# A change to a kernel

A Trainium2 kernel in Tile for eight cores. Each change is traced through the code before it is run; then its result is given, and at the end why.

## The inputs

From the reference program:

~~~python
kernel_name = 'mk_prb_d1_jaxref_r2_944f6e'
~~~

The reference program's inputs, by name, type and shape, before any split over the cores:

~~~text
L0_attn_u: bfloat16 [4, 4096, 512]
L0_attn_W_in: bfloat16 [2288, 512]
L0_attn_dt_bias: bfloat16 [32]
L0_attn_B_bias: bfloat16 [32, 64]
L0_attn_C_bias: bfloat16 [32, 64]
L0_attn_Bn_w: bfloat16 [64]
L0_attn_Cn_w: bfloat16 [64]
L0_attn_D: bfloat16 [32]
L0_attn_W_out: bfloat16 [512, 1024]
L0_ffn_Win: bfloat16 [512, 64]
L0_ffn_bin_: bfloat16 [64]
L0_ffn_W1: bfloat16 [64, 16]
L0_ffn_b1: bfloat16 [64, 16]
L0_ffn_W2: bfloat16 [64, 16]
L0_ffn_b2: bfloat16 [64]
L0_ffn_Wout: bfloat16 [64, 512]
L0_ffn_bout: bfloat16 [512]
~~~

## The kernel

This version passes the check below.

~~~python
import numpy as np
from concourse import mybir, bass
from concourse.libnrt import (
    TRN2_NUM_CORES_PER_NODE,
    PhysicalAddress,
    get_dma_mask_from_physical,
    logical_to_physical_core_id,
)
NODE = TRN2_NUM_CORES_PER_NODE
BF = mybir.dt.bfloat16
F32 = mybir.dt.float32
ALU = mybir.AluOpType
ACTF = mybir.ActivationFunctionType
AX = mybir.AxisListType
E = mybir.EngineType
NT = 16
GRP = 4
P1 = ["eye2", "eye16", "tri", "ldc"]
SHIP = [2, 2, 2, 2, 2, 2, 2, 1, 1]
EPS = 1e-5
TWO_PI = 2.0 * np.pi
def input_shard_spec():
    return {"L0_attn_u": (("core_a", "core_b"), "hbm", None)}
def _consts():
    import ml_dtypes
    bf = ml_dtypes.bfloat16
    r = np.arange(128)
    same = (r[:, None] // 64) == (r[None, :] // 64)
    f = np.zeros((128, 5, 128), np.float32)
    f[:, 0] = (r[:, None] <= r[None, :]) & same
    f[:, 1] = (r[:, None] > r[None, :]) & same
    f[:, 2] = r[:, None] > r[None, :]
    f[:, 3] = r[:, None] < 64
    f[:, 4] = r[:, None] >= 64
    par = np.zeros((128, 8), np.float32)
    par[:, 1::2] = 1.0
    b = {}
    b["eye"] = np.eye(128)
    b["eye2"] = (r[:, None] % 64) == np.arange(64)[None]
    b["eye16"] = (r[:, None] % 16) == np.arange(16)[None]
    sel = np.zeros((128, 8, 128))
    for k in range(64):
        hh = k % 32
        sel[k::64, hh // 4, (hh % 4) * 32 : (hh % 4) * 32 + 32] = 1
    b["sel"] = sel.reshape(128, 1024)
    rdc = np.zeros((128, 8, 64))
    for k in range(16):
        rdc[k, k % 8, :] = 1
    rdc[64:128] = np.where(np.arange(64)[None, :] >= np.arange(64)[:, None], 0.0, -30000.0)[:, None, :]
    rdc = np.concatenate([rdc, rdc], 2).reshape(128, 1024).astype(bf)
    ldc = np.zeros((128, 64))
    ldc[16:32] = 1
    ldc[64:128] = np.eye(64)
    b["ldc"] = ldc
    b["tri"] = f.reshape(128, 640)
    f = np.eye(32, dtype=np.float32)
    offs, cols, o = {}, [], 0
    for k in P1 + [k for k in b if k not in P1]:
        v = b[k]
        offs[k] = (o, v.shape[1])
        o += v.shape[1]
        cols.append(v.astype(np.float32))
    n1 = sum(b[k].shape[1] for k in P1)
    b1, b2 = np.concatenate(cols[: len(P1)], 1), np.concatenate(cols[len(P1) :], 1)
    return f, par, rdc, b1.astype(bf), b2.astype(bf), offs, n1
def kernel(tc, ins, outs):
    nc = tc.nc
    out = outs[0]
    p = {k.replace("L0_", ""): v for k, v in ins.items()}
    u = p["attn_u"][0]
    recv = nc.dram_tensor("recv_buf", [8, NT, 128, 512], BF)
    bd = [nc.dram_tensor(f"bd{i}", [4, 16, 8, 128], BF) for i in range(2)]
    ccd = nc.dram_tensor("ccd", [128, 16, 2048], BF)
    zd = nc.dram_tensor("zd", [128, 8, 2048], BF)
    cf_np, par_np, rd_np, c1_np, cb_np, offs, n1 = _consts()
    c1_d = nc.inline_tensor(c1_np, name="kc_ph1")
    rd_d = nc.inline_tensor(rd_np, name="kc_rd")
    cf_d = nc.inline_tensor(cf_np, name="kc_f32")
    par_d = nc.inline_tensor(par_np, name="kc_par")
    cb_d = nc.inline_tensor(cb_np, name="kc_bf16")
    V, S, G, T = nc.vector, nc.scalar, nc.gpsimd, nc.tensor
    def bc(ap, axis, shape):
        return ap.unsqueeze(axis).to_broadcast(shape)
    from contextlib import ExitStack
    with ExitStack() as st:
        P = st.enter_context(tc.sbuf_pool(name="persist", bufs=1))
        PS = st.enter_context(tc.psum_pool(name="ps", bufs=1))
        def bank(dtype=F32, shape=(128, 512), tag="bw", bufs=4):
            return PS.tile(list(shape), dtype, name=tag, tag=tag, bufs=bufs)
        nbk = [0]
        def bank1(dtype=F32, shape=(128, 512)):
            tag, bufs = (("bw", 4), ("bs", 2), ("bw", 4), ("by", 2))[nbk[0] % 4]
            nbk[0] += 1
            return PS.tile(list(shape), dtype, name=tag, tag=tag, bufs=bufs)
        cb = P.tile([128, cb_np.shape[1]], BF, name="cb")
        ub = P.tile([128, NT, 512], BF, name="ub")
        uf = u.rearrange("(n p) d -> p n d", p=128)
        nc.sync.dma_start(out=ub[:, 0:4], in_=uf[:, 0:4])
        nc.scalar.dma_start(out=cb[:], in_=cb_d[:])
        def C(name):
            o, n = offs[name]
            return c1b[:, o : o + n] if name in P1 else cb[:, o - n1 : o - n1 + n]
        pm = P.tile([128, 1], F32, name="pm")
        X = P.tile([128, NT, 1024], BF, name="X")
        WoT = P.tile([128, 8, 512], BF, name="WoT")
        WF = P.tile([65, 512], BF, name="WF")
        gT = P.tile([65, 2048], BF, name="gT")
        Btok = P.tile([128, NT, 128], BF, name="Btok")
        FB = P.tile([128, 4, 2048], BF, name="FB")
        Bfr, Bfc, Cfr, Cfc = (FB[:, k, :] for k in range(4))
        LD = P.tile([128, 4, 2048], BF, name="LD")
        CT = P.tile([128, 2048], BF, name="CT")
        TH = P.tile([128, 16, 128], BF, name="TH")
        Deye = P.tile([128, 32, 64], BF, name="Deye")
        s1 = P.tile([128, 16], F32, name="s1")
        s2 = P.tile([128, 16], F32, name="s2")
        wst = P.tile([128, NT, 32], F32, name="wst")
        dall = P.tile([128, 2 * NT, 16], F32, name="dall")
        srecv = P.tile([128, 1024], BF, name="srecv")
        s1x = ExitStack()
        A0 = s1x.enter_context(tc.sbuf_pool(name="ph1", bufs=1, reuse_waits="tile"))
        c1b = A0.tile([128, n1], BF, name="c1b")
        nc.scalar.dma_start(out=c1b[:], in_=c1_d[:])
        xnT = A0.tile([128, 4, 2048], BF, name="xnT")
        WTs = A0.tile([128, 4, 240], BF, name="WTs")
        Wf = A0.tile([128, 4, 2, 64], BF, name="Wf")
        w1b = A0.tile([128, 3, 8], BF, name="w1b")
        bsm = A0.tile([128, 2], BF, name="bsm")
        bia = A0.tile([32, 2, 64], BF, name="bia")
        hvn = A0.tile([128, 2, 32], BF, name="hvn")
        hv = A0.tile([128, 2, 32], BF, name="hv")
        bw = A0.tile([128, 2, 64], BF, name="bw")
        cf = A0.tile([32, 32], F32, name="cf")
        s1a = ExitStack()
        A = s1a.enter_context(tc.sbuf_pool(name="ph1a", bufs=1, reuse_waits="tile"))
        W = p["attn_W_in"]
        w16 = A.tile([128, 2, 512], BF, name="wn", tag="wn", bufs=2)
        nc.scalar.dma_start(out=w16[:, 0, :], in_=W[2048:2176])
        nc.scalar.dma_start(out=w16[0:112, 1, :], in_=W[2176:2288])
        nc.sync.dma_start(out=ub[:, 4:8], in_=uf[:, 4:8])
        wnat = X[:, 8:16, :].rearrange("q a (b d) -> q (a b) d", d=512)
        nc.scalar.dma_start(out=wnat[:, 0:8], in_=W[1024:2048].rearrange("(m q) d -> q m d", q=128))
        nc.sync.dma_start(out=ub[:, 8:12], in_=uf[:, 8:12])
        nc.sync.dma_start(out=ub[:, 12:16], in_=uf[:, 12:16])
        wo = X[:, 4:8, :]
        nc.scalar.dma_start(out=wo, in_=p["attn_W_out"].rearrange("(n q) i -> q n i", q=128))
        nc.scalar.dma_start(out=wnat[:, 8:16], in_=W[0:1024].rearrange("(m q) d -> q m d", q=128))
        nc.scalar.dma_start(out=cf[:], in_=cf_d[:])
        for k, nm in enumerate(("attn_dt_bias", "attn_D")):
            nc.scalar.dma_start(out=hvn[:, k, :], in_=p[nm][:].unsqueeze(0).to_broadcast([128, 32]))
        def wtrans(WT, base, jj):
            for e in range(2):
                tp = bank1(BF, (128, 4, 128))
                for k in range(4):
                    T.transpose(tp[:, k, :], wnat[:, base + jj * 2 + e, k * 128 : (k + 1) * 128], C("eye"))
                o = (e * 4 + jj) * 128
                (S.copy if e else V.tensor_copy)(WT[:, :, o : o + 128], tp[:])
        S.preload_act_table_set("natural_log_exp_and_others")
        def ln_group(g):
            mv = A.tile([128, 4, 2], F32, name="mv", tag="mv", bufs=2)
            for i in range(4):
                stt = A.tile([128, 6], F32, name="stt", tag="stt", bufs=4)
                V.bn_stats(stt[:], ub[:, g * 4 + i, :])
                V.bn_aggr(mv[:, i, :], stt[:])
            rs = A.tile([128, 4], F32, name="rs", tag="rs", bufs=2)
            V.tensor_scalar(rs[:], mv[:, :, 1], EPS, None, ALU.add)
            S.activation(rs[:], rs[:], ACTF.Ln)
            S.activation(rs[:], rs[:], ACTF.Exp, scale=-0.5)
            for i in range(4):
                n = g * 4 + i
                xn = A.tile([128, 512], BF, name="xn", tag="xn", bufs=2)
                V.tensor_scalar(
                    xn[:], ub[:, n, :], mv[:, i, 0:1], rs[:, i : i + 1], ALU.subtract, ALU.mult
                )
                tp = bank1(BF, (128, 4, 128))
                for k in range(4):
                    T.transpose(tp[:, k, :], xn[:, k * 128 : (k + 1) * 128], C("eye"))
                S.copy(xnT[:, :, n * 128 : (n + 1) * 128], tp[:])
        BCr = A.tile([128, NT, 2, 64], F32, name="BCr", tag="BCr")
        sp = A.tile([128, NT, 64], F32, name="sp")
        tr = A.tile([128, NT, 32], F32, name="tr", tag="tr")
        an = A.tile([128, NT, 16], F32, name="an")
        def small_proj(n2):
            ps = bank1(F32, (128, 2, 240))
            for h in range(2):
                n = n2 * 2 + h
                for k in range(4):
                    T.matmul(
                        ps[:, h, :], xnT[:, k, n * 128 : (n + 1) * 128], WTs[:, k, :],
                        start=(k == 0), stop=(k == 3),
                    )
            sl = slice(n2 * 2, n2 * 2 + 2)
            S.copy(BCr[:, sl].rearrange("q a b c -> q a (b c)"), ps[:, :, 0:128])
            V.tensor_tensor(
                sp[:, sl, 0:32], ps[:, :, 128:160], bc(hv[:, 0, :], 1, [128, 2, 32]), ALU.add
            )
            V.tensor_copy(sp[:, sl, 32:64], ps[:, :, 160:192])
            V.tensor_copy(tr[:, sl], ps[:, :, 192:224])
            V.tensor_copy(an[:, sl], ps[:, :, 224:240])
        def xproj(n):
            for q in range(2):
                ps = bank1()
                for k in range(4):
                    T.matmul(
                        ps[:], xnT[:, k, n * 128 : (n + 1) * 128], WT[:, k, q * 512 : (q + 1) * 512],
                        start=(k == 0), stop=(k == 3),
                    )
                S.copy(X[:, n, q * 512 : (q + 1) * 512], ps[:])
        WT = P.tile([128, 4, 1024], BF, name="WT", tag="WT", bufs=2)
        ln_group(0)
        tp = bank1(BF, (128, 4, 128))
        for k in range(4):
            T.transpose(tp[:, k, :], w16[:, 0, k * 128 : (k + 1) * 128], C("eye"))
        S.copy(WTs[:, :, 0:128], tp[:])
        tp = bank1(BF, (128, 4, 128))
        for k in range(4):
            T.transpose(tp[:, k, 0:112], w16[0:112, 1, k * 128 : (k + 1) * 128], C("eye")[0:112, 0:112])
        for g in range(3):
            for e in range(2):
                o = 128 + g * 32 + e * 16
                S.copy(
                    WTs[:, :, o : o + 16].rearrange("q k (jj r) -> q k jj r", jj=4),
                    tp[:, :, g * 32 : g * 32 + 32].rearrange("q k (jj e r) -> q k jj e r", jj=4, e=2)[
                        :, :, :, e, :
                    ],
                )
        S.copy(WTs[:, :, 224:240], tp[:, :, 96:112])
        for e in range(2):
            S.copy(
                hv[:, :, e * 16 : e * 16 + 16].rearrange("q k (jj r) -> q k jj r", jj=4),
                hvn[:].rearrange("q k (jj e r) -> q k jj e r", jj=4, e=2)[:, :, :, e, :],
            )
        wtrans(WT, 0, 0)
        wtrans(WT, 0, 1)
        ln_group(1)
        small_proj(0)
        small_proj(1)
        wtrans(WT, 0, 2)
        wtrans(WT, 0, 3)
        ln_group(2)
        small_proj(2)
        small_proj(3)
        xproj(0)
        ln_group(3)
        for n in range(8):
            jn = 2 * (n % 4) + n // 4
            tp = bank1(BF, (128, 4, 128))
            for k in range(4):
                T.transpose(tp[:, k, :], wo[:, k, jn * 128 : (jn + 1) * 128], C("eye"))
            (V.tensor_copy if n % 2 else S.copy)(WoT[:, n, :], tp[:].rearrange("q a b -> q (a b)"))
            if n == 1:
                small_proj(4)
                small_proj(5)
        xproj(1)
        small_proj(6)
        small_proj(7)
        for k, nm in enumerate(("attn_C_bias", "attn_B_bias")):
            nc.scalar.dma_start(out=bia[:, k, :], in_=p[nm][:])
        nc.scalar.dma_start(out=bw[:, 0, :], in_=p["attn_Bn_w"][:].unsqueeze(0).to_broadcast([128, 64]))
        nc.scalar.dma_start(out=bw[:, 1, :], in_=p["attn_Cn_w"][:].unsqueeze(0).to_broadcast([128, 64]))
        VV = A.tile([32, 4, 2, 4, 16], BF, name="VV", tag="tn")
        g1, g2 = bia[:, 0, 0:16], bia[:, 0, 16:32]
        b1, b2 = bia[:, 1, 0:16], bia[:, 1, 16:32]
        pr = A.tile([32, 4, 16], F32, name="pr")
        prod = {}
        for i, (nm, x0, x1) in enumerate(
            (("b1g1", b1, g1), ("b2g2", b2, g2), ("b1g2", b1, g2), ("b2g1", b2, g1))
        ):
            G.tensor_tensor(pr[:, i, :], x0, x1, ALU.mult)
            prod[nm] = pr[:, i, :]
        G.memset(VV[:], 0.0)
        d = 0
        G.memset(VV[:, 0, d, 0, :], 1.0)
        G.memset(VV[:, 1, d, 1, :], 1.0)
        def neg(o, i):
            G.tensor_scalar(o, i, -1.0, None, ALU.mult)
        G.tensor_copy(VV[:, 0, d, 2, :], g1)
        neg(VV[:, 0, d, 3, :], g2)
        G.tensor_copy(VV[:, 1, d, 2, :], g2)
        G.tensor_copy(VV[:, 1, d, 3, :], g1)
        G.tensor_copy(VV[:, 2, d, 0, :], b1)
        G.tensor_copy(VV[:, 2, d, 1, :], b2)
        G.tensor_tensor(VV[:, 2, d, 2, :], prod["b1g1"], prod["b2g2"], ALU.add)
        G.tensor_tensor(VV[:, 2, d, 3, :], prod["b2g1"], prod["b1g2"], ALU.subtract)
        neg(VV[:, 3, d, 0, :], b2)
        G.tensor_copy(VV[:, 3, d, 1, :], b1)
        G.tensor_tensor(VV[:, 3, d, 2, :], prod["b1g2"], prod["b2g1"], ALU.subtract)
        G.tensor_tensor(VV[:, 3, d, 3, :], prod["b1g1"], prod["b2g2"], ALU.add)
        G.tensor_copy(VV[:, :, 1], VV[:, :, 0])
        ss = A.tile([32, 2, 2, 2, 32], F32, name="ss", tag="kk")
        ge, be = bia[:, 0, 32:64], bia[:, 1, 32:64]
        for e in range(2):
            G.memset(ss[:, 0, e, 0, :], 1.0)
            G.tensor_copy(ss[:, 1, e, 0, :], ge)
            G.tensor_copy(ss[:, 0, e, 1, :], be)
            G.tensor_tensor(ss[:, 1, e, 1, :], be, ge, ALU.mult)
        tpv = bank1(BF, (128, 4, 32))
        for c in range(4):
            T.transpose(tpv[:, c, :], VV[:, c].rearrange("h d r i -> h (d r i)"), C("eye")[0:32, 0:32])
        Vt = A.tile([128, 4, 32], BF, name="Vt")
        for e in range(2):
            V.tensor_copy(
                Vt[:, :, e * 16 : e * 16 + 16].rearrange("q c (jj r) -> q c jj r", jj=4),
                tpv[:].rearrange("q c (jj e r) -> q c jj e r", jj=4, e=2)[:, :, :, e, :],
            )
        for e in range(2):
            for c in range(4):
                o = e * 64 + c * 16
                V.tensor_tensor(
                    TH[:, :, o : o + 16], bc(Vt[:, c, e * 16 : e * 16 + 16], 2, [128, 16, 16]),
                    bc(C("eye16"), 1, [128, 16, 16]), ALU.mult,
                )
        for k, dst in enumerate((s1, s2)):
            tq = bank1(F32, (128, 32))
            T.transpose(tq[:], ss[:, k].rearrange("h e b n -> h (e b n)"), cf[:])
            for e in range(2):
                V.tensor_copy(
                    dst[e * 64 : e * 64 + 64, :].rearrange("q (jj r) -> q jj r", jj=4),
                    tq[e * 64 : e * 64 + 64, :].rearrange("q (jj e r) -> q jj e r", jj=4, e=2)[:, :, e, :],
                )
        zero = A.tile([128, 1024], BF, name="zero", tag="xa", bufs=2)
        G.memset(zero[:], 0.0)
        for b in bd:
            nc.scalar.dma_start(
                out=b[:].rearrange("q k h t -> (q k) (h t)"), in_=zero[0:64, :]
            )
        for k in range(4):
            G.tensor_copy(
                LD[:, k, :].rearrange("q (c s) -> q c s", s=64), bc(C("ldc"), 1, [128, 32, 64])
            )
        G.tensor_tensor(
            Deye[:], bc(C("eye2"), 1, [128, 32, 64]), bc(hv[:, 1, :], 2, [128, 32, 64]), ALU.mult
        )
        t1 = A.tile([128, NT, 64], F32, name="t1", tag="t1")
        V.scalar_tensor_tensor(t1[:], sp[:], -1.0, sp[:], ALU.mult, ALU.min)
        S.activation(t1[:], t1[:], ACTF.Exp)
        S.activation(t1[:], t1[:], ACTF.Ln, bias=1.0)
        V.tensor_scalar(tr[:], tr[:], -80.0, None, ALU.max)
        S.activation(tr[:], tr[:], ACTF.Exp, scale=-1.0)
        S.activation(tr[:], tr[:], ACTF.Ln, bias=1.0)
        S.activation(tr[:], tr[:], ACTF.Exp, scale=-1.0)
        xproj(2)
        xproj(3)
        V.scalar_tensor_tensor(sp[:], sp[:], 0.0, t1[:], ALU.max, ALU.add)
        dt = sp[:, :, 0:32]
        Am = t1[:, :, 0:32]
        V.tensor_scalar(Am, sp[:, :, 32:64], -1.0, -1e-4, ALU.mult, ALU.min)
        gg = A.tile([128, NT, 32], F32, name="gg")
        la = A.tile([128, NT, 32], F32, name="la", tag="la")
        V.tensor_tensor(la[:], Am, dt, ALU.mult)
        S.activation(la[:], la[:], ACTF.Exp)
        V.tensor_scalar(gg[:], tr[:], -0.5, 1.0, ALU.mult, ALU.add)
        xproj(4)
        xproj(5)
        V.tensor_tensor(la[:], la[:], gg[:], ALU.mult)
        V.scalar_tensor_tensor(la[:], tr[:], 0.5, la[:], ALU.mult, ALU.add)
        V.tensor_scalar(la[:], la[:], 1e-18, None, ALU.max)
        S.activation(la[:], la[:], ACTF.Ln)
        lw = gg
        V.tensor_tensor(lw[:], gg[:], dt, ALU.mult)
        V.tensor_scalar(lw[:], lw[:], 1e-18, None, ALU.max)
        S.activation(lw[:], lw[:], ACTF.Ln)
        for n in range(6, 11):
            xproj(n)
        lah = A.tile([128, 2, NT, 32], BF, name="lah", tag="lah")
        V.tensor_copy(lah[:, 0], la[:])
        V.tensor_tensor(lah[:, 1], la[:], lah[:, 0], ALU.subtract)
        def triang(k):
            ps = bank1(F32, (128, NT, 32))
            for h in range(2):
                T.matmul(
                    ps[:].rearrange("q a b -> q (a b)"), C("tri")[:, k * 128 : k * 128 + 128],
                    lah[:, h].rearrange("q a b -> q (a b)"), start=(h == 0), stop=(h == 1),
                )
            return ps
        run = sp[:, :, 0:32]
        t128 = sp[:, :, 32:64]
        ps_a, ps_b = triang(3), triang(4)
        V.tensor_copy(t128, ps_a[:])
        for e in range(2):
            sl = slice(e * 64, e * 64 + 64)
            dv = dall[sl].rearrange("q (n x) k -> q n x k", x=2)
            S.activation(dv[:, :, 0, :], ps_a[sl, :, e * 16 : e * 16 + 16], ACTF.Exp)
            S.activation(dv[:, :, 1, :], ps_b[sl, :, e * 16 : e * 16 + 16], ACTF.Exp)
        V.tensor_tensor(t128, t128, ps_b[:], ALU.add)
        ps_r, ps_x = triang(2), triang(1)
        WTz = P.tile([128, 4, 1024], BF, name="WT", tag="WT", bufs=2)
        for jj in range(4):
            wtrans(WTz, 8, jj)
        V.memset(run[:, NT - 1, :], 0.0)
        for n in range(NT - 2, -1, -1):
            V.tensor_tensor(run[:, n, :], run[:, n + 1, :], t128[:, n + 1, :], ALU.add)
        V.tensor_tensor(run, run, ps_r[:], ALU.add)
        V.tensor_tensor(run, run, lw[:], ALU.add)
        wall = t1[:, :, 0:32]
        exp_a = S.activation(wall, run, ACTF.Exp)
        V.tensor_tensor(wst[:], ps_x[:], lw[:], ALU.add)
        exp_b = S.activation(wst[:], wst[:], ACTF.Exp)
        ms = A.tile([128, NT, 2], F32, name="ms")
        for h in range(2):
            sq = A.tile([128, NT // 2, 2, 64], F32, name="sq", tag="sq")
            S.activation(sq[:], BCr[:, h * 8 : h * 8 + 8], ACTF.Square)
            V.tensor_reduce(ms[:, h * 8 : h * 8 + 8], sq[:], AX.X, ALU.add)
            xproj(11 + h)
        V.tensor_scalar(ms[:], ms[:], 1.0 / 64, EPS, ALU.mult, ALU.add)
        S.activation(ms[:], ms[:], ACTF.Ln)
        last_exp = S.activation(ms[:], ms[:], ACTF.Exp, scale=-0.5)
        trig = A.tile([128, NT, 2, 16], F32, name="trig")
        kk = A.tile([128, NT, 2, 16], F32, name="kk", tag="kk")
        V.tensor_copy(trig[:, :, 0, :], an[:])
        V.tensor_scalar(trig[:, :, 1, :], an[:], float(np.pi / 2), None, ALU.add)
        V.tensor_scalar(kk[:], trig[:], float(1.0 / TWO_PI), 12582912.0, ALU.mult, ALU.add)
        V.tensor_scalar(kk[:], kk[:], -12582912.0, -6.28125, ALU.add, ALU.mult)
        V.tensor_tensor(trig[:], trig[:], kk[:], ALU.add)
        V.tensor_scalar(kk[:], kk[:], float((TWO_PI - 6.28125) / 6.28125), None, ALU.mult)
        V.tensor_tensor(trig[:], trig[:], kk[:], ALU.add)
        V.tensor_scalar(trig[:], trig[:], 3.1415925, -3.1415925, ALU.min, ALU.max)
        with tc.issue_after(last_exp.ins), tc.issue_after(exp_a.ins), tc.issue_after(exp_b.ins):
            S.preload_act_table_set("silu_and_others")
            S.activation(trig[:], trig[:], ACTF.Sin)
        V.tensor_tensor(BCr[:], BCr[:], bc(ms[:], 3, [128, NT, 2, 64]), ALU.mult)
        G.tensor_tensor(BCr[:], BCr[:], bc(bw[:], 1, [128, NT, 2, 64]), ALU.mult)
        tok = A.tile([128, NT, 2, 64], BF, name="tok", tag="sq")
        sh = [128, NT, 2, 16]
        cosb, sinb = bc(trig[:, :, 1, :], 2, sh), bc(trig[:, :, 0, :], 2, sh)
        v1, v2 = BCr[:, :, :, 0:16], BCr[:, :, :, 16:32]
        tm = kk
        tn = A.tile([128, NT, 2, 16], F32, name="tn", tag="tn")
        V.tensor_tensor(tn[:], v1, cosb, ALU.mult)
        V.tensor_tensor(tm[:], v2, sinb, ALU.mult)
        V.tensor_tensor(tok[:, :, :, 0:16], tn[:], tm[:], ALU.subtract)
        V.tensor_tensor(tn[:], v1, sinb, ALU.mult)
        V.tensor_tensor(tm[:], v2, cosb, ALU.mult)
        V.tensor_tensor(tok[:, :, :, 16:32], tn[:], tm[:], ALU.add)
        V.tensor_copy(tok[:, :, :, 32:48], cosb)
        V.tensor_copy(tok[:, :, :, 48:64], sinb)
        V.tensor_copy(Btok[:, :, 0:64], tok[:, :, 0, :])
        V.tensor_copy(Btok[:, :, 64:96], BCr[:, :, 0, 32:64])
        V.memset(Btok[:, :, 96:128], 1.0)
        cc2 = A.tile([128, NT, 2, 32], BF, name="cc2")
        for h in range(2):
            V.tensor_copy(cc2[:, :, h, :], BCr[:, :, 1, 32:64])
        for n in range(13, 16):
            xproj(n)
        ps_c = triang(0)
        cum = t128
        V.tensor_copy(cum, ps_c[:])
        vS = lw
        V.tensor_tensor(vS[:], lw[:], cum, ALU.subtract)
        hl = A.tile([128, NT, 2, 2, 32], BF, name="hl")
        hv4 = hl[:, :, 0].rearrange("p n a b -> p n (a b)").rearrange("p n (q a h) -> p n q a h", q=4, a=2)
        vS4 = vS[:].rearrange("p n (q h) -> p n q h", q=4)
        for n in range(0, NT, 8):
            V.tensor_copy(hv4[:, n : n + 8, :, 0, :], vS4[:, n : n + 8])
            V.tensor_tensor(
                hv4[:, n : n + 8, :, 1, :], vS4[:, n : n + 8], hv4[:, n : n + 8, :, 0, :], ALU.subtract
            )
        V.tensor_copy(hl[:, :, 1, 0, :], cum)
        V.tensor_tensor(hl[:, :, 1, 1, :], cum, hl[:, :, 1, 0, :], ALU.subtract)
        sf = [bank(tag="bs", bufs=2), bank(tag="bs", bufs=2)]
        for n in range(NT):
            xa = A.tile([128, 1024], BF, name="xa", tag="xa", bufs=2)
            V.tensor_tensor(
                xa[:].rearrange("q (h p) -> q h p", p=32),
                X[:, n, :].rearrange("q (h p) -> q h p", p=32),
                bc(wall[:, n, :], 2, [128, 32, 32]), ALU.mult,
            )
            for rc in range(2):
                for e in range(2):
                    T.matmul(
                        sf[rc][e * 64 : e * 64 + 64, :], Btok[:, n, rc * 64 : rc * 64 + 64],
                        xa[:, e * 512 : e * 512 + 512], start=(n == 0), stop=(n == NT - 1),
                    )
            sl = slice(n * 128, (n + 1) * 128)
            tp = bank(BF, (128, 5, 128))
            for d in range(2):
                ds_ = slice(d * 64, d * 64 + 64)
                for k, src in enumerate(
                    (Btok[:, n, 0:64], Btok[:, n, 64:128], tok[:, n, 1, :], cc2[:, n].rearrange("q a b -> q (a b)"))
                ):
                    T.transpose(tp[ds_, k, :], src, C("eye"))
            T.transpose(tp[:, 4, :], hl[:, n].rearrange("p c a b -> p (c a b)"), C("eye"))
            S.copy(FB[:, :, sl], tp[:, 0:4, :])
            S.copy(CT[:, sl], tp[:, 4, :])
        for k in range(4):
            nc.sync.dma_start(out=LD[0:16, k, :], in_=CT[k * 16 : k * 16 + 16, :])
        nc.sync.dma_start(out=CT[0:64, :], in_=CT[64:128, :])
        sfin = A.tile([128, 1024], BF, name="sfin", tag="xa", bufs=2)
        for rc in range(2):
            S.copy(sfin[:, rc * 512 : rc * 512 + 512], sf[rc][:])
        pid = nc.sync.partition_id()
        nc.sync.dma_start(out=pm[:], in_=par_d[:, bass.ds(pid, 1)])
        for d in range(2):
            nc.scalar.dma_start(
                out=Wf[:, :, d, :], in_=p["ffn_Win"].rearrange("(k q) m -> q k m", q=128)
            )
        for k, nm in enumerate(("ffn_W1", "ffn_b1", "ffn_W2")):
            for half in range(2):
                nc.scalar.dma_start(
                    out=w1b[half * 64 : half * 64 + 64, k, :], in_=p[nm][:, half * 8 : half * 8 + 8]
                )
        for half in range(2):
            nc.scalar.dma_start(
                out=bsm[half * 64 : half * 64 + 64, 0:1], in_=p["ffn_bin_"][:].unsqueeze(1)
            )
            nc.scalar.dma_start(
                out=bsm[half * 64 : half * 64 + 64, 1:2], in_=p["ffn_b2"][:].unsqueeze(1)
            )
        nc.scalar.dma_start(out=WF[0:64, :], in_=p["ffn_Wout"][:])
        nc.scalar.dma_start(out=WF[64:65, :], in_=p["ffn_bout"][:].unsqueeze(0))
        zt_tags = ["tr", "la", "lah"]
        def zpair(g, j):
            tsl = slice(g * 512, (g + 1) * 512)
            tag = zt_tags.pop(0)
            zt_tags.append(tag)
            zt = A.tile([128, 2, 512], BF, name="zt", tag=tag)
            for h in range(2):
                ps = bank()
                for k in range(4):
                    T.matmul(
                        ps[:], WTz[:, k, (j + h) * 128 : (j + h + 1) * 128], xnT[:, k, tsl],
                        start=(k == 0), stop=(k == 3),
                    )
                S.activation(zt[:, h, :], ps[:], ACTF.Silu)
            nc.sync.dma_start(out=zd[:, j : j + 2, tsl], in_=zt[:])
        for g in range(1):
            for j in range(0, 8, 2):
                zpair(g, j)
        def cfeat(k, tag):
            m = 2 if tag == "BCr" else 1
            ct = A.tile([128, m, 2048], BF, name="ct", tag=tag)
            for h in range(m):
                V.tensor_scalar(
                    ct[:, h, :], Cfc, s1[:, k + h : k + h + 1], s2[:, k + h : k + h + 1], ALU.mult, ALU.add
                )
            nc.gpsimd.dma_start(out=ccd[:, k : k + m, :], in_=ct[:])
        cc = st.enter_context(
            tc.collective(
                replica_groups=[list(range(8))], shared_outs=[recv[:], srecv[:]], sems=len(SHIP) + 1
            )
        )
        for arm in tc.SwitchCoreId([E.Pool], n=4 * NODE):
            r = arm.logical % 8
            ph = logical_to_physical_core_id(arm.logical - r + (r ^ 1), arm.node_id_4, trn_type="TRN2")
            pa = PhysicalAddress.from_phys(ph)
            mask = get_dma_mask_from_physical(arm.pa.phys, ph)
            cc.remote_dma(
                srecv[:], sfin[:], remote_sem=cc.sems[len(SHIP)], pid=pa.pnc, routing_id=pa.rid,
                dma_engine_mask=mask,
            )
        for k in range(0, 16, 4):
            cfeat(k, "BCr")
            cfeat(k + 2, "sq")
            cfeat(k + 3, "t1")
        for j in range(0, 8, 2):
            zpair(1, j)
        w1f = A.tile([128, 3, 8], F32, name="w1f")
        V.tensor_copy(w1f[:], w1b[:])
        nb1 = A.tile([128, 8], F32, name="nb1")
        V.tensor_scalar(nb1[:], w1f[:, 1, :], -1.0, None, ALU.mult)
        bsf = A.tile([128, 2], F32, name="bsf")
        V.tensor_copy(bsf[:], bsm[:])
        W2d = A.tile([128, 8, 64], BF, name="W2d", tag="kk")
        V.tensor_tensor(
            W2d[:], bc(C("eye2"), 1, [128, 8, 64]), bc(w1b[:, 2, :], 2, [128, 8, 64]), ALU.mult
        )
        gp = bank1(F32, (128, 1))
        gc = A.tile([128, 1], F32, name="gc")
        for h in range(2):
            hs = slice(h * 64, h * 64 + 64)
            for k in range(8):
                T.matmul(gp[hs], W2d[:, k, :], w1b[:, 1, k : k + 1], start=(k == 0), stop=(k == 7))
        V.tensor_tensor(gc[:], gp[:], bsf[:, 1:2], ALU.add)
        G.memset(gT[64:65, :], 1.0)
        for g2 in range(2):
            sd = A.tile([128, 2, 512], BF, name="sd", tag="tn")
            for h in range(2):
                tsl = slice((g2 * 2 + h) * 512, (g2 * 2 + h + 1) * 512)
                ps = bank()
                for k in range(4):
                    T.matmul(
                        ps[:], Wf[:, k].rearrange("q a m -> q (a m)"), xnT[:, k, tsl],
                        start=(k == 0), stop=(k == 3),
                    )
                S.activation(sd[:, h, :], ps[:], ACTF.Identity, bias=bsf[:, 0:1])
            pg = bank(F32, tag="by", bufs=2)
            for k in range(8):
                rl = A.tile([128, 2, 512], BF, name="rl", tag="xa", bufs=2)
                V.tensor_scalar(
                    rl[:], sd[:], w1f[:, 0, k : k + 1], nb1[:, k : k + 1], ALU.mult, ALU.max
                )
                for h in range(2):
                    T.matmul(
                        pg[h * 64 : h * 64 + 64], W2d[:, k, :], rl[:, h, :], start=(k == 0), stop=(k == 7)
                    )
            for h in range(2):
                tsl = slice((g2 * 2 + h) * 512, (g2 * 2 + h + 1) * 512)
                S.activation(
                    gT[0:64, tsl], pg[h * 64 : h * 64 + 64], ACTF.Identity, bias=gc[h * 64 : h * 64 + 64]
                )
            for j in range(0, 8, 2):
                zpair(2 + g2, j)
        s1a.close()
        s1x.close()
        B2 = st.enter_context(tc.sbuf_pool(name="ph2", bufs=1, reuse_waits="tile"))
        S.preload_act_table_set("exp_and_others")
        RD = []
        for i in range(2):
            RD.append(P.tile([128, 4, 8, 128], BF, name="RD", tag="WT", bufs=2))
            for k in range(4):
                (nc.sync if k % 2 else nc.scalar).dma_start(
                    out=RD[i][:, k].rearrange("q h t -> q (h t)"), in_=rd_d[:]
                )
        outv = out.rearrange("b (h n p) d -> (b h) n p d", h=2, p=128)
        cc.wait_inc(cc.sems[len(SHIP)], 16, acquire=[srecv[:]])
        Sst = []
        for rc in range(2):
            t = B2.tile([128, 16, 32], BF, name="Sst", tag=f"Sst{rc}", bufs=4)
            V.tensor_scalar(
                t[:].rearrange("q k p -> q (k p)"), srecv[:, rc * 512 : rc * 512 + 512], pm[:, 0:1], None, ALU.mult
            )
            Sst.append(t)
        def rank0_phys(arm):
            base = arm.logical - arm.logical % 8
            return logical_to_physical_core_id(base, arm.node_id_4, trn_type="TRN2")
        def arrivals(arm, p0, cnt):
            base = arm.logical - arm.logical % 8
            n = 0
            for r in range(1, 8):
                ph = logical_to_physical_core_id(base + r, arm.node_id_4, trn_type="TRN2")
                n += cnt * bin(get_dma_mask_from_physical(ph, p0)).count("1")
            return n
        starts = [sum(SHIP[:i]) for i in range(len(SHIP) + 1)]
        def ship(g):
            for arm in tc.SwitchCoreId([E.Pool, E.SP], n=4 * NODE):
                r = arm.logical % 8
                p0 = rank0_phys(arm)
                if r == 0:
                    if g >= 1:
                        a, b = starts[g - 1], starts[g]
                        nc.sync.dma_start(
                            out=outv[0, a:b].rearrange("n q d -> q n d"), in_=ub[:, a:b, :]
                        )
                        cc.wait_inc(cc.sems[g - 1], arrivals(arm, p0, SHIP[g - 1]), acquire=[recv[:]])
                        nc.sync.dma_start(out=outv[1:8, a:b], in_=recv[1:8, a:b])
                elif g < len(SHIP):
                    pa0 = PhysicalAddress.from_phys(p0)
                    mask = get_dma_mask_from_physical(arm.pa.phys, p0)
                    for n in range(starts[g], starts[g + 1]):
                        cc.remote_dma(
                            recv[r, n], ub[:, n, :], remote_sem=cc.sems[g], pid=pa0.pnc,
                            routing_id=pa0.rid, dma_engine_mask=mask,
                        )
        selv = C("sel").rearrange("q (j m) -> q j m", j=8)
        Crs, ecs, zss, Ccs = {}, {}, {}, {}
        def group_tiles(g):
            Crs[g] = B2.tile([128, 16, 256], BF, name="Cr", tag="Cr", bufs=2)
            ecs[g] = B2.tile([128, 8, 256], BF, name="ecB", tag="ecB", bufs=2)
        def group_c(g, k, eng=None):
            tsl = slice(g * 256, (g + 1) * 256)
            ps = [bank(F32, (128, 2, 256)), bank(F32, (128, 2, 256))]
            for m in range(2):
                for h in range(2):
                    hs = slice(h * 64, h * 64 + 64)
                    T.matmul(
                        ps[h][:, m, :], TH[hs, k + 2 * m + h, :], Cfr[hs, tsl], start=True, stop=True
                    )
            for h in range(2):
                (S.copy if h == 0 or not eng else eng)(Crs[g][:, k + h : k + h + 3 : 2, :], ps[h][:])
        def group_e(g, j):
            tsl = slice(g * 256, (g + 1) * 256)
            ps = [bank(F32, (128, 2, 256)), bank(F32, (128, 2, 256))]
            for m in range(2):
                for h in range(2):
                    hs = slice(h * 64, h * 64 + 64)
                    T.matmul(ps[h][:, m, :], selv[hs, j + 2 * m + h, :], CT[hs, tsl], start=True, stop=True)
            for h in range(2):
                S.activation(ecs[g][:, j + h : j + h + 3 : 2, :], ps[h][:], ACTF.Exp)
        def group_half(g, half, eng=None):
            group_c(g, half * 8, eng)
            group_c(g, half * 8 + 4, eng)
            group_e(g, half * 4)
        def load_tile(n):
            zss[n] = B2.tile([128, 8, 128], BF, name="zs", tag="zs", bufs=2)
            nc.sync.dma_start(out=zss[n][:], in_=zd[:, :, n * 128 : (n + 1) * 128])
            Ccs[n] = B2.tile([128, 16, 128], BF, name="Cc", tag="Cc", bufs=2)
            nc.sync.dma_start(out=Ccs[n][:], in_=ccd[:, :, n * 128 : (n + 1) * 128])
        def load_rd(n):
            rd, b = RD[n % 2], bd[n % 2]
            for k in range(2):
                dg = bass.AP(
                    tensor=b[:].tensor, offset=k * 8 * 8 * 128,
                    ap=[[16 * 8 * 128, 4], [8 * 128 + 128, 8], [1, 128]],
                )
                nc.sync.dma_start(out=dg, in_=CT[k * 32 : k * 32 + 32, n * 128 : (n + 1) * 128])
            nc.sync.dma_start(out=rd[16:32], in_=b[:].rearrange("q k h t -> k q h t"))
        Ms, MGs, xcs, Ys = {}, {}, {}, {}
        def mk_xc(n):
            xcs[n] = B2.tile([128, 1024], BF, name="xc", tag="xc", bufs=2)
            G.tensor_tensor(
                xcs[n][:].rearrange("q (h p) -> q h p", p=32),
                X[:, n, :].rearrange("q (h p) -> q h p", p=32),
                bc(wst[:, n, :], 2, [128, 32, 32]), ALU.mult,
            )
        def d_part(n, q):
            rd = RD[n % 2]
            pd = bank(F32, (128, 8, 64))
            for x in range(2):
                o = n * 128 + x * 64
                T.matmul(
                    pd[x * 64 : x * 64 + 64], LD[:, q, o : o + 64], rd[:, q, :, x * 64 : x * 64 + 64],
                    start=True, stop=True,
                )
            M = B2.tile([128, 8, 64], BF, name="M", tag="M", bufs=8)
            S.activation(M[:], pd[:], ACTF.Exp)
            Ms[n, q] = M
        def g_pair(n, q2):
            nl = (n % 2) * 128
            Cr, Cc = Crs[n // 2], Ccs[n]
            pgs = [bank(F32, (128, 8, 64)) for _ in range(2)]
            for rc in range(2):
                for x in range(2):
                    ts = slice(n * 128 + x * 64, n * 128 + x * 64 + 64)
                    for e in range(2):
                        es = slice(e * 64, e * 64 + 64)
                        o = pgs[e][x * 64 : x * 64 + 64]
                        if rc == 0:
                            cs = Cr[es, q2 * 8 : q2 * 8 + 8, nl + x * 64 : nl + x * 64 + 64]
                            T.matmul(o, Bfr[es, ts], cs, start=True, stop=False)
                        else:
                            cs = Cc[es, q2 * 8 : q2 * 8 + 8, x * 64 : x * 64 + 64]
                            T.matmul(o, Bfc[es, ts], cs, start=False, stop=True)
            return pgs
        def mg(n, q2, pgs, es=(0, 1)):
            for e in es:
                q = e * 2 + q2
                MG = B2.tile([128, 8, 64], BF, name="MG", tag="MG", bufs=6)
                V.tensor_tensor(MG[:], pgs[e][:], Ms.pop((n, q))[:], ALU.mult)
                MGs[n, q] = MG
        def yi_part(n, x, yi):
            xs = slice(x * 64, x * 64 + 64)
            nl = (n % 2) * 128
            Cr, Cc = Crs[n // 2], Ccs[n]
            for rc in range(2):
                for jj in range(4):
                    for r in range(4):
                        for e in range(2):
                            es = slice(e * 64, e * 64 + 64)
                            k = jj * 4 + r
                            cs = Cc[es, k, xs] if rc else Cr[es, k, nl + x * 64 : nl + x * 64 + 64]
                            T.matmul(
                                yi[e][r * 32 : r * 32 + 32, jj, xs], states[2 * n + x, rc][es, k, :], cs,
                                start=(x == 0 and rc == 0 and jj == 0), stop=(rc == 1),
                                skip_group_check=True, tile_position=(e * 64, r * 32),
                            )
        states = {}
        def sd_part(c, rc):
            Sd = B2.tile([128, 16, 32], F32, name="Sd", tag="Sd", bufs=2)
            G.tensor_tensor(Sd[:], states[c, rc][:], bc(dall[:, c, :], 2, [128, 16, 32]), ALU.mult)
            return Sd
        def ds_part(n, rc):
            out_ = [bank(F32, (128, 16, 32), tag="bs", bufs=2) for _ in range(2)]
            for e in range(2):
                for x in range(2):
                    xs = slice(x * 64, x * 64 + 64)
                    T.matmul(
                        out_[x][e * 64 : e * 64 + 64], Btok[xs, n, rc * 64 : rc * 64 + 64],
                        xcs[n][xs, e * 512 : e * 512 + 512], start=True, stop=True,
                    )
            return out_
        def s_add(c, rc, Sd, pS):
            t = B2.tile([128, 16, 32], BF, name="Sst", tag=f"Sst{rc}", bufs=4)
            V.tensor_tensor(t[:], pS[c % 2][:], Sd[:], ALU.add)
            states[c + 1, rc] = t
        def yt_part(n):
            nl = n * 128
            yts = [bank(F32, (128, 8, 64)), bank(F32, (128, 8, 64))]
            for dm in range(2):
                for j in range(8):
                    for r in range(4):
                        hh = j * 4 + r
                        for x in range(2):
                            xs = slice(x * 64, x * 64 + 64)
                            rhs = MGs[n, hh // 8][xs, hh % 8, :] if dm else Deye[xs, hh, :]
                            T.matmul(
                                yts[x][r * 32 : r * 32 + 32, j, :], X[xs, n, hh * 32 : hh * 32 + 32], rhs,
                                start=(dm == 0 and j == 0), stop=(dm == 1), skip_group_check=True,
                                tile_position=(x * 64, r * 32),
                            )
            ysb = B2.tile([128, 8, 128], BF, name="ysb", tag="ysb", bufs=1)
            for x in range(2):
                S.copy(ysb[:, :, x * 64 : x * 64 + 64], yts[x][:])
            return ysb
        def out_start(n):
            po = bank()
            for j in range(5):
                T.matmul(po[:], Ys[n][:, j, :], WoT[:, j, :], start=(j == 0), stop=False)
            return po
        def out_end(n, po):
            for j in range(5, 8):
                T.matmul(po[:], Ys[n][:, j, :], WoT[:, j, :], start=False, stop=False)
            T.matmul(po[:], gT[:, n * 128 : (n + 1) * 128], WF[:], start=False, stop=True)
            V.tensor_tensor(ub[:, n, :], po[:], ub[:, n, :], ALU.add)
        st.enter_context(tc.manual_schedule(engines={E.PE, E.DVE, E.Activation, E.Pool}))
        states[0, 0], states[0, 1] = Sst
        last = 2 * NT - 1
        load_rd(0)
        group_tiles(0)
        load_tile(0)
        load_rd(1)
        load_tile(1)
        mk_xc(0)
        Sds = [sd_part(0, 0), sd_part(0, 1)]
        group_half(0, 0, V.tensor_copy)
        pS = ds_part(0, 0)
        s_add(0, 0, Sds[0], pS)
        Sd1 = sd_part(1, 0)
        mk_xc(1)
        for q in range(4):
            d_part(0, q)
        group_half(0, 1, V.tensor_copy)
        s_add(1, 0, Sd1, pS)
        pS = ds_part(0, 1)
        s_add(0, 1, Sds[1], pS)
        Sd1 = sd_part(1, 1)
        pg = [g_pair(0, 0)]
        mg(0, 0, pg[0])
        pg = g_pair(0, 1)
        s_add(1, 1, Sd1, pS)
        mg(0, 1, pg)
        group_tiles(1)
        group_half(1, 0, V.tensor_copy)
        for q in range(4):
            d_part(1, q)
        load_rd(2)
        shipped = 0
        for n in range(NT):
            nxt = n + 1 < NT
            nl = (n % 2) * 128
            c1 = 2 * n + 2
            two = nxt and c1 + 1 < last
            grp = None
            if n % 2 == 1 and n // 2 + 2 < 8:
                grp = (n // 2 + 2, 0)
                group_tiles(grp[0])
            elif n % 2 == 0 and n // 2 + 1 < 8:
                grp = (n // 2 + 1, 1)
            if nxt:
                Sd0 = [sd_part(c1, 0), sd_part(c1, 1)]
                if n + 2 < NT:
                    mk_xc(n + 2)
            else:
                out_end(n - 1, out_start(n - 1))
                ship(shipped)
                shipped += 1
            yi = [bank(F32, (128, 4, 128), tag="by", bufs=2) for _ in range(2)]
            for x in range(2):
                yi_part(n, x, yi)
            t_ = B2.tile([128, 8, 128], BF, name="t_", tag="t_", bufs=1)
            ecB = ecs[n // 2]
            for e in range(2):
                V.tensor_tensor(
                    t_[:, e * 4 : e * 4 + 4, :], yi[e][:], ecB[:, e * 4 : e * 4 + 4, nl : nl + 128], ALU.mult
                )
            if n + 3 < NT:
                load_rd(n + 3)
            if n + 2 < NT:
                for q in range(4):
                    d_part(n + 2, q)
                load_tile(n + 2)
            if nxt:
                mg(n + 1, 0, g_pair(n + 1, 0))
                pS0 = ds_part(n + 1, 0)
                s_add(c1, 0, Sd0[0], pS0)
            ysb = yt_part(n)
            if nxt:
                pg = g_pair(n + 1, 1)
                mg(n + 1, 1, pg, (0,))
                if two:
                    s_add(c1 + 1, 0, sd_part(c1 + 1, 0), pS0)
                mg(n + 1, 1, pg, (1,))
            if grp:
                group_c(grp[0], grp[1] * 8)
            if 0 < n and nxt:
                po = out_start(n - 1)
            V.tensor_tensor(t_[:], t_[:], ysb[:], ALU.add)
            if nxt:
                pS1 = ds_part(n + 1, 1)
                s_add(c1, 1, Sd0[1], pS1)
            if grp:
                group_e(grp[0], grp[1] * 4)
            Y = B2.tile([128, 8, 128], BF, name="Y", tag="Y", bufs=2)
            Ys[n] = Y
            V.tensor_tensor(Y[:], t_[:], zss[n][:], ALU.mult)
            if 0 < n and nxt:
                out_end(n - 1, po)
            if grp:
                group_c(grp[0], grp[1] * 8 + 4)
            if two:
                s_add(c1 + 1, 1, sd_part(c1 + 1, 1), pS1)
            while shipped < len(SHIP) and starts[shipped + 1] <= n:
                ship(shipped)
                shipped += 1
        out_end(NT - 1, out_start(NT - 1))
        while shipped <= len(SHIP):
            ship(shipped)
            shipped += 1
~~~

## The check

Each version is built for the chip and then run in the instruction-level simulator with its race detector on. The run must end, and the outputs must be finite and agree with the reference within bounds. A version can fail by a data race, a semaphore race, a deadlock, NaN or inf, wrong values, a read of memory that it has not written, or a refusal by the build. The simulator fills memory that was never written with NaN and refuses most reads of bytes that still belong to an earlier tile. Tile gives a tile its slot at its first write; tiles of one tag take their slots in the order in which the code first writes them, while other ready work may be reordered; a deadlock over slots is found when the kernel is built. The race detector takes semaphore waits and drains, with what follows from them, as order. Queue order serves between TensorE's matmuls and transposes, except in the row-tile case below; on another engine it does not order a compute instruction's write after an earlier compute instruction's read, whatever the distance. It also counts as data races, when nothing orders them, two engines on one PSUM bank and 32-partition quadrant, reads included; two matmuls from different row tiles of one tiling mode into one bank and quadrant; and two Pool instructions in which different Q7 cores both read or both write the same 16 partitions, the cores being counted from each operand's start partition. A wait on an engine's compute instruction covers its earlier compute instructions. Most reads of SBUF or PSUM bytes last written under another tensor's name are refused, padding included.

## Change 1, to the kernel above

~~~diff
--- before.py
+++ after.py
@@ -111,7 +111,7 @@
         LD = P.tile([128, 4, 2048], BF, name="LD")
         CT = P.tile([128, 2048], BF, name="CT")
         TH = P.tile([128, 16, 128], BF, name="TH")
-        Deye = P.tile([128, 32, 64], BF, name="Deye")
+        Dv = P.tile([128, 32], BF, name="Dv")
         s1 = P.tile([128, 16], F32, name="s1")
         s2 = P.tile([128, 16], F32, name="s2")
         wst = P.tile([128, NT, 32], F32, name="wst")
@@ -328,9 +328,7 @@
             G.tensor_copy(
                 LD[:, k, :].rearrange("q (c s) -> q c s", s=64), bc(C("ldc"), 1, [128, 32, 64])
             )
-        G.tensor_tensor(
-            Deye[:], bc(C("eye2"), 1, [128, 32, 64]), bc(hv[:, 1, :], 2, [128, 32, 64]), ALU.mult
-        )
+        G.tensor_copy(Dv[:], hv[:, 1, :])
         t1 = A.tile([128, NT, 64], F32, name="t1", tag="t1")
         V.scalar_tensor_tensor(t1[:], sp[:], -1.0, sp[:], ALU.mult, ALU.min)
         S.activation(t1[:], t1[:], ACTF.Exp)
@@ -694,7 +692,7 @@
                 )
                 nc.sync.dma_start(out=dg, in_=CT[k * 32 : k * 32 + 32, n * 128 : (n + 1) * 128])
             nc.sync.dma_start(out=rd[16:32], in_=b[:].rearrange("q k h t -> k q h t"))
-        Ms, MGs, xcs, Ys = {}, {}, {}, {}
+        Ms, MGs, xcs, Ys, dxs = {}, {}, {}, {}, {}
         def mk_xc(n):
             xcs[n] = B2.tile([128, 1024], BF, name="xc", tag="xc", bufs=2)
             G.tensor_tensor(
@@ -772,24 +770,37 @@
             t = B2.tile([128, 16, 32], BF, name="Sst", tag=f"Sst{rc}", bufs=4)
             V.tensor_tensor(t[:], pS[c % 2][:], Sd[:], ALU.add)
             states[c + 1, rc] = t
+        def mk_dx(n):
+            dxs[n] = B2.tile([128, 1024], BF, name="dx", tag="dx", bufs=2)
+            G.tensor_tensor(
+                dxs[n][:].rearrange("q (h p) -> q h p", p=32),
+                X[:, n, :].rearrange("q (h p) -> q h p", p=32),
+                bc(Dv[:], 2, [128, 32, 32]), ALU.mult,
+            )
         def yt_part(n):
-            nl = n * 128
-            yts = [bank(F32, (128, 8, 64)), bank(F32, (128, 8, 64))]
-            for dm in range(2):
-                for j in range(8):
-                    for r in range(4):
+            yts = [bank(F32, (128, 4, 128)), bank(F32, (128, 4, 128))]
+            dx = dxs.pop(n)
+            for j in range(4):
+                for b in range(2):
+                    jb = b * 4 + j
+                    T.matmul(
+                        yts[b][:, j, :], dx[:, jb * 128 : (jb + 1) * 128], C("eye"),
+                        start=(j == 0), stop=False, skip_group_check=True,
+                    )
+            for i in range(8):
+                for r in range(4):
+                    for x in range(2):
+                        xs = slice(x * 64, x * 64 + 64)
+                        j = (i + 4 * x) % 8
                         hh = j * 4 + r
-                        for x in range(2):
-                            xs = slice(x * 64, x * 64 + 64)
-                            rhs = MGs[n, hh // 8][xs, hh % 8, :] if dm else Deye[xs, hh, :]
-                            T.matmul(
-                                yts[x][r * 32 : r * 32 + 32, j, :], X[xs, n, hh * 32 : hh * 32 + 32], rhs,
-                                start=(dm == 0 and j == 0), stop=(dm == 1), skip_group_check=True,
-                                tile_position=(x * 64, r * 32),
-                            )
+                        T.matmul(
+                            yts[j // 4][r * 32 : r * 32 + 32, j % 4, xs], X[xs, n, hh * 32 : hh * 32 + 32],
+                            MGs[n, hh // 8][xs, hh % 8, :], start=False, stop=True,
+                            skip_group_check=True, tile_position=(x * 64, r * 32),
+                        )
             ysb = B2.tile([128, 8, 128], BF, name="ysb", tag="ysb", bufs=1)
             for x in range(2):
-                S.copy(ysb[:, :, x * 64 : x * 64 + 64], yts[x][:])
+                S.copy(ysb[:, x * 4 : x * 4 + 4, :], yts[x][:])
             return ysb
         def out_start(n):
             po = bank()
@@ -816,6 +827,7 @@
         s_add(0, 0, Sds[0], pS)
         Sd1 = sd_part(1, 0)
         mk_xc(1)
+        mk_dx(0)
         for q in range(4):
             d_part(0, q)
         group_half(0, 1, V.tensor_copy)
@@ -849,6 +861,7 @@
                 Sd0 = [sd_part(c1, 0), sd_part(c1, 1)]
                 if n + 2 < NT:
                     mk_xc(n + 2)
+                mk_dx(n + 1)
             else:
                 out_end(n - 1, out_start(n - 1))
                 ship(shipped)
~~~

### Trace

1. The diff, hunk by hunk.
 - `Deye` ([128,32,64] BF, 4096 B per partition) becomes `Dv` ([128,32] BF, 64 B) in the persist pool.
 - The Pool multiply that filled `Deye` becomes `G.tensor_copy(Dv[:], hv[:, 1, :])`.
 - A dictionary `dxs` is added.
 - `mk_dx(n)` is new: a Pool multiply of `X[:, n]` by `Dv` into tag `dx`, bufs 2, 2048 B each.
 - `yt_part` now takes two banks of tag `bw` shaped [128,4,128], split by head block `j // 4` and no longer by token half `x`. Eight full-array identity matmuls come first, then 64 matmuls on 64x32 tiles.
 - The `S.copy` destinations become `ysb[:, x*4 : x*4+4, :]`.
 - Calls: `mk_dx(0)` in the prologue, and `mk_dx(n + 1)` in the loop under `if nxt`.

2. `Dv`: who writes it before the first read? `hv` is filled by two `S.copy` calls (e = 0, 1), each covering 16 of the 32 columns, both k. `G.tensor_copy(Dv[:], hv[:, 1, :])` then copies all 32 columns while `hv` is still open in `ph1`. `Dv` is persistent, and no later line writes it. The multiply in `mk_dx` is SBUF to SBUF on Pool, with every operand starting at partition 0, so each Q7 core reads its own 16 partitions. The operands are legal.

3. Space. Persist loses 4096 B and gains 64 B. `ph2` gains 2 x 2048 = 4096 B. Phase 2 grows by 64 B, plus any padding of the small tile; phase 1 shrinks by about 4 KiB. The growth is small.

4. Can the slots of `dx` lock up?
 - `mk_dx(0)` takes slot 0 in the prologue.
 - At n=0 `mk_dx(1)` takes slot 1, and `yt_part(0)` later reads `dx` 0.
 - At n=1 `mk_dx(2)` needs slot 0, last read by `yt_part(0)` of the trip before. That read stands earlier in PE order and depends on nothing from this Pool instruction.
 - At n=14 `mk_dx(15)` is written. At n=15 `nxt` is false, and `yt_part(15)` pops 15.
 Every pop finds its tile, and no cycle appears.

5. Do the identity matmuls compute the D term? `T.matmul(yts[b][:, j, :], dx[:, jb*128 : (jb+1)*128], C("eye"))` gives out[m, t] = dx[t, jb*128+m]. With m = r*32+p that is head jb*4+r, channel p, token t. The second loop writes `yts[j // 4][r*32.., j % 4, xs]` for hh = j*4+r, contracted over the tokens of half x, and lands on the same head and token. `ysb[:, x*4 + j, :]` restores j = 0..7 with tokens 0..127, as `t_` expects. `eye` is outside `P1`, so it lives in the persistent `cb`.

6. Do the accumulate bits hold? For b=0 the j=0 matmul has start true and covers all 128 partitions, so it clears the bank's bits in all four quadrants and then writes columns 0..127. For j=1..3 start is false, the bits are clear, and the values overwrite. The same holds for b=1 in its own bank. All 512 columns of both banks then have their bits set, and the 64 later matmuls, all with `start=False`, add. The bank is 4 x 128 x 4 = 2048 B, exactly one. The sums come out right if the writes are sound.

7. Which row tile writes which bank? `tile_position=(x * 64, r * 32)` puts x=0 on row tile 0 and x=1 on row tile 64, both of 64 rows by 32 columns. With `j = (i + 4 * x) % 8`:
 - i=0: x=0 has j=0, bank A; x=1 has j=4, bank B.
 - i=3: x=0 has j=3, bank A; x=1 has j=7, bank B.
 - i=4: x=0 has j=4, bank B; x=1 has j=0, bank A.
 - i=7: x=0 has j=7, bank B; x=1 has j=3, bank A.
 The rotation keeps the two members of each adjacent pair in different banks. Over the whole loop, though, each bank is written by both row tiles, in all four quadrants.

8. Is the handover from i=3 to i=4 ordered by anything? The PE order is:
 - i=3, r=0, x=1: bank B, partitions 0..31, row tile 64.
 - then the six matmuls of i=3 for r=1, 2, 3.
 - i=4, r=0, x=0: bank B, partitions 0..31, row tile 0.
 - i=4, r=0, x=1: bank A, partitions 0..31, row tile 64, after i=3, r=0, x=0 on row tile 0 in that quadrant.
 At r=3 the gap shrinks: i=3, r=3, x=1 and i=4, r=3, x=0 share bank B, partitions 96..127. Six matmuls lie between them, all of the same tiling mode, and none drains the array. The bytes are disjoint (token halves 64..127 and 0..63), but the PSUM page of the Trainium skill says that two TensorE writes from different row tiles of one tiling mode into one bank and quadrant raise the collision error or give wrong sums, and that software must order them.

9. Could a semaphore wait fall between them? The operands at i=4 are `X`, persistent and long complete, and `MGs`. `MGs[n,0]` and `MGs[n,2]` are first read at i=0; `MGs[n,1]` (hh=8) and `MGs[n,3]` (hh=24) at i=2. At i=4, x=0 reads hh=16, `MGs[n,2]`, already waited for. No other engine touches the two banks before the `S.copy` after the loop. So i=4 carries no new wait, and a wait for an `MG` tile would in any case rest on a DVE instruction that does not depend on the matmul at i=3. Between two TensorE instructions there is queue order only, which the check does not accept across row tiles.

10. Does the identity prelude add a second case? It uses the full 128-row array, a different tiling mode from the 64x32 matmuls, so that pair is not the listed kind. Nor does it separate i=3 from i=4, since it precedes both.

11. How do the neighbours keep this rule? In `yi_part`, `yi[e]` is tied to row tile e*64; in `g_pair`, `pgs[e]` likewise; in `ds_part`, `out_[x]` is tied to x; in `group_c`, `ps[h]` to h. The old `yts[x]` was tied to x as well, and the change removes that tie. Reuse of a `bw` slot by another tile passes through a reader on ACT or DVE whose completion PE waits for, so those handovers are ordered; the one inside the new loop has no such reader.

12. Weighing. Values, bits, slots, space and the first reads of `Dv` and `dx` all close. What remains is the crossing at i=4, present in every `yt_part` from n=0 on and fixed by PE's program order, so no schedule avoids it. The forecast is a PSUM bank conflict between row tiles, reported as a data race.

Verdict before the run: it fails with a data race (chance of passing: 6 in 100).

### Result

The version failed with a data race.

~~~text
concourse.bass_interp.WorkerRaceCondition: Worker process crashed during simulation: 1 (exit code 1), 2 (exit code 1), 3 (exit code 1), 4 (exit code 1), 5 (exit code 1), 6 (exit code 1), 7 (exit code 1), 8 (exit code 1)
Worker 1 raised bass_rust.PsumBankConflict: PSUM bank conflict (core 0): PE WRITE(bw_2633) and the earlier PE WRITE(bw_2633) both use PSUM bank 2, partitions 0-31, and nothing orders them: the earlier instruction is PE instruction #2066 and engine PE is only synchronized with PE instructions through #1974. PSUM collision: two Tensor Engine matmuls from different row tiles (stationary operands at SBUF partitions 64 and 0, tiling mode 64x32) write the same PSUM bank quadrant (partitions 0-31 and 0-31) without ordering. The PE array runs different row tiles of one tiling mode concurrently; on trn [cut]
Prior Instruction I-2667 :  PE Matmult out=[dt.float32@bw_2633_set+448:[[512, 32], [1, 64]]] in=[dt.bfloat16@MG_2391_set+33024:[[512, 64], [1, 64]], dt.bfloat16@X_105_set+1049472:[[16384, 64], [1, 32]]] start_tensor_calc=False stop_tensor_calc=True tile_size=(64, 32) tile_position=(64, 0) ldweights=False  layer=timed_kernel
Current Instruction I-2674 :  PE Matmult out=[dt.float32@bw_2633_set:[[512, 32], [1, 64]]] in=[dt.bfloat16@MG_2375_set:[[512, 64], [1, 64]], dt.bfloat16@X_105_set+512:[[16384, 64], [1, 32]]] start_tensor_calc=False stop_tensor_calc=True tile_size=(64, 32) tile_position=(0, 0) ldweights=False  layer=timed_kernel
Prior Instruction Traceback:
File "kernel.py", line 888, in kernel
ysb = yt_part(n)
File "kernel.py", line 796, in yt_part
T.matmul(
~~~

## Trying a fix

Step 8 found this: I-2667 (row tile 64, offset 448, j=7, x=1) and I-2674 (row tile 0, offset 0, j=4, x=0) share `bw_2633`, bank 2, partitions 0-31. The message's end is cut. Each bank must keep one row tile.

~~~diff
--- before.py
+++ after.py
@@ -779,11 +779,11 @@
             )
         def yt_part(n):
-            yts = [bank(F32, (128, 4, 128)), bank(F32, (128, 4, 128))]
+            yts = [bank(F32, (128, 8, 64)), bank(F32, (128, 8, 64))]
             dx = dxs.pop(n)
-            for j in range(4):
-                for b in range(2):
-                    jb = b * 4 + j
+            for j in range(8):
+                for x in range(2):
                     T.matmul(
-                        yts[b][:, j, :], dx[:, jb * 128 : (jb + 1) * 128], C("eye"),
+                        yts[x][:, j, :], dx[:, j * 128 : (j + 1) * 128],
+                        C("eye")[:, x * 64 : x * 64 + 64],
                         start=(j == 0), stop=False, skip_group_check=True,
                     )
@@ -795,5 +795,5 @@
                         hh = j * 4 + r
                         T.matmul(
-                            yts[j // 4][r * 32 : r * 32 + 32, j % 4, xs], X[xs, n, hh * 32 : hh * 32 + 32],
+                            yts[x][r * 32 : r * 32 + 32, j, :], X[xs, n, hh * 32 : hh * 32 + 32],
                             MGs[n, hh // 8][xs, hh % 8, :], start=False, stop=True,
                             skip_group_check=True, tile_position=(x * 64, r * 32),
@@ -801,5 +801,5 @@
             ysb = B2.tile([128, 8, 128], BF, name="ysb", tag="ysb", bufs=1)
             for x in range(2):
-                S.copy(ysb[:, x * 4 : x * 4 + 4, :], yts[x][:])
+                S.copy(ysb[:, :, x * 64 : x * 64 + 64], yts[x][:])
             return ysb
         def out_start(n):
~~~

`yts[x]` now receives 64x32 matmuls only from row tile `x * 64`, so the crossing is gone. Sixteen full-array identity matmuls of 64 columns fill 8 x 64 = 512 columns per bank, and j=0 clears each bank once. The failing run already passed full-array writes followed by each row tile. Slots and space stay as built. The remaining risks are the bf16 rounding of `dx` and a fault later in the run that the early stop hid; both seem small. Chance of passing: 90 in 100.

The patched version passed the check.

The run confirms that tying `yts[x]` to row tile `x * 64` removes the conflict and that outputs with the rounded `dx` stay within bounds; the patched version was not run on a chip. The patch cures the fault and keeps `Dv` and `mk_dx`. It gives up the split by head block and the eight 128-column identity matmuls, now sixteen of 64 columns. The rotation of `j` stays, though the banks no longer need it. The try's sentence "Each bank must keep one row tile" is stricter than the rule: two row tiles may write one bank in different quadrants, or in one quadrant when something orders the writes.

## Why change 1 failed

The deciding rule is on the PSUM page of the Trainium skill: different row tiles of one tiling mode must not write one bank and quadrant unordered, disjoint columns included. Before the change, choosing the bank by token half, `yts[x]`, protected these lines. A chip would be exposed too: that page measured error 1004 for such writes at four or more fp32 columns, and these have 64. The failing version was not run on a chip.

The trace in hindsight. Steps 7 and 8 decided it. The synchronization stopping at #1974 agrees with step 9: it shows that no wait orders PE behind #2066, though it does not show that no wait of any kind falls between the two writes. Step 8 is false in "At r=3 the gap shrinks": six matmuls lie between the pair at r=3, the same six as at r=0 in number. The patched version keeps `Dv` and `mk_dx`, which supports steps 2 to 4 on first reads, space and slots. The values of the failing layout, steps 5 and 6, were not run to an output.

To carry over. When a change re-indexes which PSUM tile a row-tiled matmul writes, list for every bank and quadrant the row tiles that write it over the whole loop, not just in adjacent pairs. A rotation that separates neighbours can still hand a bank from one row tile to another with nothing ordering the writes.
